# A change to a kernel

A Trainium2 kernel in raw Bass. Each change is traced through the code before it is run; then its result is given, and at the end why.

## The inputs

From the reference program:

~~~python
kernel_name = 'mk_conv_seq_d1_conv_nhwc128_r2_e515cf'
_drawn_inputs = setup_inputs
def setup_inputs(seed: int=0):
    np.random.seed(seed)
    _w = jnp.asarray
    def _rec_inputs():
        import jax
        import jax.numpy as jnp
        _gk = jax.random.key(seed)
        x = -0.0002928 + 1 * jax.random.normal(jax.random.fold_in(_gk, 1), (8, 32, 32, 64), jnp.float32)
        return x
    x = _rec_inputs()
    def _L0_conv_setup():
        import jax, jax.numpy as jnp
        import numpy as np
        GROUPS = 8
        EPS = 1e-05
        def group_norm(x, gamma, beta):
            B, H, W, C = x.shape
            g = GROUPS
            xg = x.reshape(B, H, W, g, C // g)
            mean = jnp.mean(xg, axis=(1, 2, 4), keepdims=True)
            var = jnp.var(xg, axis=(1, 2, 4), keepdims=True)
            xg = (xg - mean) / jnp.sqrt(var + EPS)
            return gamma * xg.reshape(B, H, W, C) + beta
        key = jax.random.key(seed)
        ks = jax.random.split(key, 6)
        B, H, W, C = (8, 32, 32, 64)
        s = 1.0 / np.sqrt(C)
        return {'x': jax.random.normal(ks[0], (B, H, W, C), jnp.float32), 'gamma': jnp.ones((C,), jnp.float32), 'beta': jnp.zeros((C,), jnp.float32), 'wq': jax.random.normal(ks[1], (C, C), jnp.float32) * s, 'bq': jnp.zeros((C,), jnp.float32), 'wk': jax.random.normal(ks[2], (C, C), jnp.float32) * s, 'bk': jnp.zeros((C,), jnp.float32), 'wv': jax.random.normal(ks[3], (C, C), jnp.float32) * s, 'bv': jnp.zeros((C,), jnp.float32), 'wp': jax.random.normal(ks[4], (C, C), jnp.float32) * s, 'bp': jnp.zeros((C,), jnp.float32)}
    _L0_conv_all = _L0_conv_setup()
    _L0_conv_in = {k: v for k, v in _L0_conv_all.items() if k in ('gamma', 'beta', 'wq', 'bq', 'wk', 'bk', 'wv', 'bv', 'wp', 'bp')}
    del _L0_conv_all
    return {'x': x, 'L0_conv_gamma': _L0_conv_in['gamma'], 'L0_conv_beta': _L0_conv_in['beta'], 'L0_conv_wq': _L0_conv_in['wq'], 'L0_conv_bq': _L0_conv_in['bq'], 'L0_conv_wk': _L0_conv_in['wk'], 'L0_conv_bk': _L0_conv_in['bk'], 'L0_conv_wv': _L0_conv_in['wv'], 'L0_conv_bv': _L0_conv_in['bv'], 'L0_conv_wp': _L0_conv_in['wp'], 'L0_conv_bp': _L0_conv_in['bp']}
def setup_inputs(seed=0):
    import zlib
    import numpy as np
    out = dict(_drawn_inputs(seed))
    spreads = {'L0_conv_gamma': (1.0, 0.2),
     'L0_conv_beta': (0.0, 0.1),
     'L0_conv_bq': (0.0, 0.562),
     'L0_conv_bk': (0.0, 0.8),
     'L0_conv_bv': (0.0, 0.1),
     'L0_conv_bp': (0.0, 0.1)}
    factors = {}
    for name, (base, spread) in spreads.items():
        noise = np.random.default_rng([zlib.crc32(name.encode()), seed]).standard_normal(out[name].shape)
        drawn = base * np.exp(spread * noise) if base else spread * noise
        out[name] = jnp.asarray(drawn.astype(out[name].dtype))
    for name, factor in factors.items():
        out[name] = (out[name] * factor).astype(out[name].dtype)
    return out
~~~

## The kernel

This version passes the check below. Parts that the changes do not touch are left out, as marked.

~~~python
import numpy as np
import concourse.bass as bass
from concourse import mybir
from contextlib import ExitStack
def attention_block(nc, x, bp, beta, packed_in, x_turned, out):
    fp32 = mybir.dt.float32
    fp32r = mybir.dt.float32r
    ALU = mybir.AluOpType
    ACT = mybir.ActivationFunctionType
    AX = mybir.AxisListType
    BATCH, HEIGHT, WIDTH, C = x.shape
    PIXELS = HEIGHT * WIDTH
    P = 128
    T = PIXELS // P
    HALF = PIXELS // 2
    PAIRS = T // 2
    DEN_TILES = 4
    ROWS = P // DEN_TILES
    SCALE = float(C) ** -0.5
    EPS = 1e-5
    RING = 3
    SUMS = T - 1
    DMA = 16
    COLUMNS = 5
    CONSTS = 2 * P + COLUMNS
    x_nat = x.rearrange("b h w c -> b (h w) c").rearrange("b (p t) c -> b p (t c)", p=P)
    out_nat = out.rearrange("b h w c -> b (h w) c").rearrange("b (p t) c -> b p (t c)", p=P)
    def in_all_partitions(v):
        return v.rearrange("(o c) -> o c", o=1).to_broadcast([P, C])
    ctx = ExitStack()
    with ctx:
        def sb(name, shape, dt=fp32):
            return ctx.enter_context(nc.sbuf_tensor(name, shape, dt))
        def ps(name, shape):
            return ctx.enter_context(nc.psum_tensor(name, shape, fp32))
        def sem(name):
            return ctx.enter_context(nc.semaphore(name))
# ... lines 38 to 61 left out
        residual = [sb(f"residual{z}", [P, T * C]) for z in range(BATCH)]
# ... lines 63 to 69 left out
        inv_den = sb("inv_den", [P, BATCH, T])
# ... lines 71 to 88 left out
        y_out = [sb(f"y_out{u}", [P, T * C]) for u in range(2)]
        scores = [ps(f"scores{u}", [P, PIXELS]) for u in range(2)]
# ... lines 91 to 98 left out
        max_placed = [sem(f"max_placed{u}") for u in range(2)]
        y_stored = [sem(f"y_stored{u}") for u in range(2)]
# ... lines 101 to 103 left out
        guard_done = sem("guard_done")
# ... lines 105 to 139 left out
        q_first_lo_done = sem("q_first_lo_done")
        q_lo_done = sem("q_lo_done")
        k_first_hi_done = sem("k_first_hi_done")
        k_hi_done = sem("k_hi_done")
        keys_done = sem("keys_done")
        first_step_done = sem("first_step_done")
        step_done = sem("step_done")
        first_lo_done = sem("first_lo_done")
        step_hi_done = sem("step_hi_done")
        step_lo_done = sem("step_lo_done")
        chunk_made = sem("chunk_made")
        max_done = sem("max_done")
        maxT_made = sem("maxT_made")
        maxT_copied = sem("maxT_copied")
        scores_made = sem("scores_made")
        exp_done = sem("exp_done")
        pv_done = sem("pv_done")
        attn_copied = sem("attn_copied")
        sum_done = sem("sum_done")
        last_sum_done = sem("last_sum_done")
        den_made = sem("den_made")
        den_copied = sem("den_copied")
        den_turned = sem("den_turned")
        inv_done = sem("inv_done")
        w_vp_s_done = sem("w_vp_s_done")
        y_made = sem("y_made")
        y_mul_done = sem("y_mul_done")
        y_done = sem("y_done")
        def pixels(ap):
            return ap.rearrange("p (t c) -> p t c", t=T)
        def per_channel(ap):
            return ap.unsqueeze(1).to_broadcast([P, T, C])
        def exists(b):
            return b < BATCH
        def flip_of(b, i):
            return (i + 1) % 2 if b == 0 else i % 2
        MEAN_ROW = slice(2 * P, 2 * P + C)
        GAIN_ROW = slice(2 * P + C, 3 * P)
        FIRST_GAIN_ROW = slice(3 * P, 3 * P + C)
        BIAS_ROW = slice(3 * P + C, 4 * P)
        LAST = BATCH - 1
        block = ctx.enter_context(nc.Block())
        @block.sync
        def _(sp):
            def load_turned(z):
                sp.dma_start(x_T[z][:, :], x_turned[z]).then_inc(xT_loaded[z], DMA)
            def load_x(z):
                sp.dma_start(values[z][:, :], x_nat[z]).then_inc(x_loaded[z], DMA)
            def place_max(p):
                sp.wait_ge(maxT_copied, p)
                if p <= 2:
                    sp.wait_ge(rows_cleared, 2)
                else:
                    sp.wait_ge(scores_made, T * (p - 1))
                for row in (0, C):
                    sp.dma_start(max_rows[p % 2][row:row + 1, :].bitcast(fp32).rearrange("o (t q) -> o t q", t=T),
                                 max_T[p % 2][:, :].bitcast(fp32)).then_inc(max_placed[p % 2], DMA)
            def store(b):
                sp.wait_ge(y_done, b + 1)
                sp.dma_start(out_nat[b], y_out[b % 2][:, :]).then_inc(y_stored[b % 2], DMA)
            load_turned(0)
            sp.dma_start(packed[:, 0:CONSTS], packed_in[:, 0:CONSTS]).then_inc(consts_loaded, DMA)
            load_turned(1)
            sp.dma_start(packed[:, CONSTS:], packed_in[:, CONSTS:]).then_inc(weights_loaded, DMA)
            for of, to in ((bp, bp_all), (beta, beta_all)):
                sp.dma_start(to[:, :], in_all_partitions(of)).then_inc(rows_loaded, DMA)
            load_x(0)
            load_turned(2)
            load_x(1)
            for z in range(3, BATCH):
                load_turned(z)
                load_x(z - 1)
            load_x(LAST)
            for b in range(LAST):
                place_max(b + 1)
                if b > 0:
                    store(b - 1)
            store(LAST - 1)
            for h in range(2):
                half = slice(h * HALF // 2, (h + 1) * HALF // 2)
                sp.wait_ge(y_done, LAST + PAIRS * (h + 1))
                sp.dma_start(out_nat[LAST][:, half], y_out[LAST % 2][:, half]).then_inc(last_stored, DMA)
            sp.wait_ge(y_stored[0], DMA * (BATCH // 2))
            sp.wait_ge(y_stored[1], DMA * (BATCH // 2 - 1))
            sp.wait_ge(last_stored, 2 * DMA)
        @block.gpsimd
        def _(pool):
            def rstd_of(z):
                pool.wait_ge(var_eps_done, z + 1)
                nc.gpsimd.tensor_tensor(rstd[:, z:z + 1], var_eps[:, z:z + 1], minus_half[:, :],
                                        ALU.pow).then_inc(rstd_done, 1)
            def first_steps(s):
                pool.wait_ge(keys_done, s + 1)
                nc.gpsimd.tensor_tensor(step[s][:, :], keys[s][:, P:HALF], keys[s][:, 0:HALF - P],
                                        ALU.subtract).then_inc(first_step_done, 1)
            def split_first(s):
                if s == 0:
                    pool.wait_ge(k_first_hi_done, 1)
                    pool.wait_ge(keys_done, 1)
                else:
                    pool.wait_ge(k_hi_done, s)
                if s >= RING:
                    pool.wait_ge(scores_made, T * (s - RING + 1))
                nc.gpsimd.tensor_tensor(first_lo[s % RING][:, :], keys[s % 2][:, 0:P],
                                        k_hi[s % RING][:, 0:P].bitcast(fp32), ALU.subtract).then_inc(first_lo_done, 1)
            def split_step(s):
                pool.wait_ge(step_hi_done, s + 1)
                nc.gpsimd.tensor_tensor(step_lo[s % RING][:, :], step[s % 2][:, :],
                                        step_hi[s % RING][:, :].bitcast(fp32), ALU.subtract).then_inc(step_lo_done, 1)
            def sum_probs(b, i):
                if i == 1:
                    pool.wait_ge(exp_done, T * b + 2)
                    if b >= 2:
                        pool.wait_ge(den_made, b - 1)
                    so_far = probs[0]
                else:
                    pool.wait_ge(exp_done, T * b + i + 1)
                    pool.wait_ge(sum_done, SUMS * b + i - 1)
                    so_far = prob_sum[b % 2]
                nc.gpsimd.tensor_tensor(prob_sum[b % 2][:, :], so_far[:, :], probs[i][:, :],
                                        ALU.add).then_inc(sum_done, 1)
            nc.gpsimd.memset(minus_half[:, :], -0.5).then_inc(half_done, 1)
            pool.wait_ge(half_done, 1)
            nc.gpsimd.memset(max_rows[0][:, :].bitcast(fp32), 0.0).then_inc(rows_cleared, 1)
            nc.gpsimd.memset(max_rows[1][:, :].bitcast(fp32), 0.0).then_inc(rows_cleared, 1)
            rstd_of(0)
            pool.wait_ge(rows_loaded, 2 * DMA)
            nc.gpsimd.tensor_tensor(beta_bp[:, :], beta_all[:, :], bp_all[:, :], ALU.add).then_inc(beta_bp_done, 1)
            rstd_of(1)
            first_steps(0)
# ... lines 270 to 291 left out
        def _(act):
            def sum_turned(z):
                act.wait_ge(xT_loaded[z], DMA)
                if z > 1:
                    act.wait_ge(sum_T_done, z - 1)
                nc.scalar.activation(unused[0][:, :], x_T[z][:, :], ACT.Copy,
                                     accum_out=sum_T[:, z:z + 1]).then_inc(sum_T_done, 1)
            def copy_mean(z):
                act.wait_ge(mean_made, z + 1)
                if z == 3:
                    act.wait_ge(var_eps_done, z)
                if z > 3:
                    act.wait_ge(den_made, z - 3)
                nc.scalar.copy(minus_mean[:, z:z + 1], misc[:, 2 * P:2 * P + 1]).then_inc(mean_done, 1)
            def sum_squares(z):
                if z < 2:
                    act.wait_ge(first_mean_done, z + 1)
                else:
                    act.wait_ge(mean_done, z - 1)
                if z > 0:
                    act.wait_ge(squares_done, z)
                nc.scalar.activation(unused[1][:, :], x_T[z][:, :], ACT.Square, bias=minus_mean[:, z:z + 1],
                                     accum_out=square_sum[:, z:z + 1]).then_inc(squares_done, 1)
            def gain_of(s):
                act.wait_ge(rstd_done, s + 1)
                nc.scalar.activation(gain_col[:, s:s + 1], rstd[:, s:s + 1], ACT.Identity,
                                     scale=gamma_col).then_inc(gain_done, 1)
            def round_q(s, x_half, made_in):
                half = slice(x_half * HALF, (x_half + 1) * HALF)
                if x_half == 0:
                    act.wait_ge(q_made, s + 1)
                nc.scalar.activation(q_hi[s % RING][:, half], made_in, ACT.Identity,
                                     bias=bias_q[:, 0:1]).then_inc(q_hi_done, 1)
            def copy_keys(s, made_in):
                act.wait_ge(k_made, s + 1)
                if s == 0:
                    act.wait_ge(k_first_hi_done, 1)
                if s >= 2:
                    act.wait_ge(first_lo_done, s - 1)
                nc.scalar.activation(keys[s % 2][:, :], made_in, ACT.Identity,
                                     bias=bias_k[:, 0:1]).then_inc(keys_done, 1)
            def round_k(s):
                act.wait_ge(keys_done, s + 1)
                nc.scalar.copy(k_hi[s % RING][:, :], keys[s % 2][:, :]).then_inc(k_hi_done, 1)
            def round_step(s):
                if s < 2:
                    act.wait_ge(first_step_done, s + 1)
                else:
                    act.wait_ge(step_done, s - 1)
                nc.scalar.copy(step_hi[s % RING][:, :], step[s % 2][:, :]).then_inc(step_hi_done, 1)
            def exp_tile(b, i):
                act.wait_ge(scores_made, T * b + i + 1)
                if b > 0:
                    act.wait_ge(pv_done, T * (b - 1) + i + 1)
                    act.wait_ge(sum_done, SUMS * (b - 1) + max(i, 1))
                nc.scalar.activation(probs[i][:, :], scores[flip_of(b, i)][:, :], ACT.Exp,
                                     scale=SCALE).then_inc(exp_done, 1)
            def copy_attn(b):
                act.wait_ge(pv_done, T * b + T)
                if b >= 2:
                    act.wait_ge(y_made, b - 1)
                nc.scalar.copy(attn_T[b % 2][:, :], attn[:, :]).then_inc(attn_copied, 1)
            def copy_den(b, made_in):
                act.wait_ge(den_made, b + 1)
                if b >= 2:
                    act.wait_ge(den_turned, b - 1)
                nc.scalar.copy(den_rows[b % 2][:, :], made_in[:, 0:PIXELS // DEN_TILES]).then_inc(den_copied, 1)
            def scale_w_vp(b):
                if b >= 2:
                    act.wait_ge(y_made, b - 1)
                if b == 0:
                    act.wait_ge(first_gain_done, 1)
                else:
                    act.wait_ge(gain_done, b)
                nc.scalar.activation(w_vp_s[b % 2][:, :], w_vp[:, :], ACT.Identity,
                                     scale=gain_col[:, b:b + 1]).then_inc(w_vp_s_done, 1)
            act.wait_ge(ones_done, 1)
            nc.scalar.activation(table_use[:, :], ones[:, 0:1], ACT.Exp)
            act.wait_ge(consts_loaded, DMA)
            nc.scalar.activation(minus_identity[:, :], identity, ACT.Identity, scale=-1.0).then_inc(minus_identity_done, 1)
            sum_squares(0)
            sum_turned(1)
# ... lines 374 to 397 left out
            nc.scalar.activation(xn[1][:, :], centred_T[:, :], ACT.Identity,
                                 scale=gain_col[:, 1:2]).then_inc(second_xn_done, 1)
            round_step(0)
            sum_turned(2)
# ... lines 402 to 407 left out
            for b in range(BATCH):
# ... lines 409 to 421 left out
                if exists(z):
                    copy_mean(z)
                if b == LAST:
                    scale_w_vp(b - 1)
                if b > 0:
                    copy_den(b - 1, misc)
                exp_tile(b, 4)
                if b == 0:
                    gain_of(s)
                if exists(z):
                    sum_squares(z)
                exp_tile(b, 5)
                if 0 < b < LAST:
                    scale_w_vp(b - 1)
                exp_tile(b, 6)
                exp_tile(b, 7)
                if exists(s):
                    round_q(s, 0, scores[1][:, 0:HALF])
                    copy_keys(s, scores[0][:, 0:HALF])
                    round_q(s, 1, scores[1][:, HALF:PIXELS])
                    round_k(s)
                    round_step(s)
            scale_w_vp(LAST)
            copy_den(LAST, wide)
            act.wait_ge(pv_done, T * BATCH)
            for h in range(2):
                half = slice(h * HALF // 2, (h + 1) * HALF // 2)
                nc.scalar.copy(attn_T[LAST % 2][:, half], attn[:, half]).then_inc(attn_copied, 1)
        @block.vector
        def _(dve):
            def add_eps(z, minus_variance):
                dve.wait_ge(var_made, z + 1)
                if z >= 3:
                    dve.wait_ge(maxT_made, z - 2)
                nc.vector.tensor_scalar(var_eps[:, z:z + 1], minus_variance, -1.0, EPS, ALU.mult,
                                        ALU.add).then_inc(var_eps_done, 1)
            def normalise(s):
                dve.wait_ge(gain_done, s)
                dve.wait_ge(mean_done, s - 1)
                dve.wait_ge(q_made, s - 1)
                dve.wait_ge(k_made, s - 1)
                nc.vector.tensor_scalar(xn[s % 2][:, :], x_T[s][:, :], minus_mean[:, s:s + 1], gain_col[:, s:s + 1],
                                        ALU.add, ALU.mult).then_inc(xn_done, 1)
            def centre(s):
                dve.wait_ge(x_loaded[s], DMA)
                if s == 0:
                    dve.wait_ge(first_mean_row_made, 1)
                else:
                    dve.wait_ge(rows_made, s)
                    if s >= 2:
                        dve.wait_ge(den_turned, s - 1)
                nc.vector.tensor_tensor(pixels(values[s][:, :]), pixels(values[s][:, :]), per_channel(misc[:, MEAN_ROW]),
                                        ALU.add).then_inc(centred_done, 1)
            def scale(s):
                dve.wait_ge(rows_made, max(s, 1))
                dve.wait_ge(centred_done, s + 1)
                gain_row = misc[:, FIRST_GAIN_ROW if s == 0 else GAIN_ROW]
                nc.vector.tensor_tensor(pixels(residual[s][:, :]), pixels(values[s][:, :]), per_channel(gain_row),
                                        ALU.mult).then_inc(scaled_done, 1)
            def add_bias(s):
                dve.wait_ge(scaled_done, s + 1)
                nc.vector.tensor_tensor(pixels(residual[s][:, :]), pixels(residual[s][:, :]),
                                        per_channel(misc[:, BIAS_ROW]), ALU.add).then_inc(residual_done, 1)
            def split_q(s, x_half, made_in):
                half = slice(x_half * HALF, (x_half + 1) * HALF)
                dve.wait_ge(q_hi_done, 2 * s + x_half + 1)
                nc.vector.scalar_tensor_tensor(q_lo[s % RING][:, half], made_in, bias_q[:, 0:1],
                                               q_hi[s % RING][:, half].bitcast(fp32), ALU.add,
                                               ALU.subtract).then_inc(q_lo_done, 1)
            def key_steps(s):
                dve.wait_ge(keys_done, s + 1)
                dve.wait_ge(step_lo_done, s - 1)
                nc.vector.scalar_tensor_tensor(step[s % 2][:, :], scores[0][:, P:HALF], bias_k[:, 0:1],
                                               keys[s % 2][:, 0:HALF - P], ALU.add,
                                               ALU.subtract).then_inc(step_done, 1)
            def reduce_chunk(p, j, made_in):
                if not exists(p):
                    return
                dve.wait_ge(chunk_made, T * p + j + 1)
                nc.vector.reduce_max(chunk_max[:, p, j:j + 1], made_in[:, :], AX.X).then_inc(max_done, 1)
            def copy_maxT(p):
                dve.wait_ge(maxT_made, p)
                if p >= 3:
                    dve.wait_ge(max_placed[p % 2], 2 * DMA * ((p - 1) // 2))
                nc.vector.tensor_copy(max_T[p % 2][:, :], misc[0:T, 0:P]).then_inc(maxT_copied, 1)
            def invert(b, made_in):
                dve.wait_ge(den_turned, b + 1)
                turned = made_in[:, 0:2 * P:ROWS].rearrange("p (k a c) -> p k a c", k=2, a=2)
                nc.vector.reciprocal(inv_den[:, b, :].rearrange("p (c k a) -> p k a c", c=2, k=2),
                                     turned).then_inc(inv_done, 1)
            def divide(b):
                dve.wait_ge(y_made, b + 1)
                dve.wait_ge(inv_done, b + 1)
                nc.vector.tensor_tensor(pixels(misc[:, :]), pixels(misc[:, :]),
                                        inv_den[:, b, :].unsqueeze(2).to_broadcast([P, T, C]),
                                        ALU.mult).then_inc(y_mul_done, 1)
            def finish(b):
                dve.wait_ge(y_mul_done, b + 1)
                dve.wait_ge(residual_done, b + 1)
                if b >= 2:
                    dve.wait_ge(y_stored[b % 2], DMA * (b // 2))
                nc.vector.tensor_tensor(y_out[b % 2][:, :], misc[:, :], residual[b][:, :],
                                        ALU.add).then_inc(y_done, 1)
            def sum_last(b, i):
                if i == 1:
                    dve.wait_ge(exp_done, T * b + 2)
                    dve.wait_ge(den_made, b - 1)
                    so_far = probs[0]
                else:
                    dve.wait_ge(exp_done, T * b + i + 1)
                    dve.wait_ge(last_sum_done, i - 1)
                    so_far = prob_sum[b % 2]
                nc.vector.tensor_tensor(prob_sum[b % 2][:, :], so_far[:, :], probs[i][:, :],
                                        ALU.add).then_inc(last_sum_done, 1)
            nc.vector.memset(ones[:, :], 1.0).then_inc(ones_done, 1)
            nc.vector.memset(minus_ones[:, :], -1.0).then_inc(minus_done, 1)
            nc.vector.memset(w_vp[:, :], 0.0).then_inc(zeros_done, 1)
            dve.wait_ge(minus_done, 1)
            nc.vector.tensor_copy(guard[:, :], minus_ones[:, :]).then_inc(guard_done, 1)
            dve.wait_ge(xT_loaded[0], DMA)
            nc.vector.reduce_sum(sum_T[:, 0:1], x_T[0][:, :], AX.X).then_inc(first_sum_done, 1)
            dve.wait_ge(mean_made, 1)
            nc.vector.tensor_copy(minus_mean[:, 0:1], attn[:, 0:1]).then_inc(first_mean_done, 1)
            add_eps(0, attn[:, 1:2])
            dve.wait_ge(consts_loaded, DMA)
            dve.wait_ge(rstd_done, 1)
            nc.vector.tensor_tensor(gain_col[:, 0:1], rstd[:, 0:1], gamma_col, ALU.mult).then_inc(first_gain_done, 1)
            dve.wait_ge(first_mean_done, 1)
            dve.wait_ge(first_gain_done, 1)
            nc.vector.tensor_scalar(xn[0][:, :], x_T[0][:, :], minus_mean[:, 0:1], gain_col[:, 0:1],
                                    ALU.add, ALU.mult).then_inc(first_xn_done, 1)
            dve.wait_ge(mean_made, 2)
            dve.wait_ge(biases_made, 1)
            nc.vector.tensor_copy(minus_mean[:, 1:2], wide[:, HALF + 2:HALF + 3]).then_inc(first_mean_done, 1)
            nc.vector.tensor_tensor(bias_q[:, :], wide[:, HALF:HALF + 1], bq_col, ALU.add).then_inc(bias_qk_done, 1)
            nc.vector.tensor_tensor(bias_k[:, :], wide[:, HALF + 1:HALF + 2], bk_col, ALU.add).then_inc(bias_qk_done, 1)
            dve.wait_ge(beta_bp_done, 1)
            dve.wait_ge(bias_out_made, 1)
            nc.vector.tensor_tensor(bias_out[:, :], wide[:, P:P + C], beta_bp[:, :], ALU.add).then_inc(bias_out_done, 1)
            dve.wait_ge(bias_qk_done, 2)
            dve.wait_ge(k_made, 1)
            nc.vector.tensor_scalar(k_hi[0][:, :], attn[:, :], bias_k[:, 0:1], None, ALU.add).then_inc(k_first_hi_done, 1)
            centre(0)
            add_eps(1, wide[:, HALF + 3:HALF + 4])
# ... lines 566 to 570 left out
            for b in range(LAST):
# ... lines 572 to 591 left out
                if b == 0:
                    scale(0)
                reduce_chunk(p, 5, wide)
                if b == 0:
                    add_bias(0)
                scale(p)
                reduce_chunk(p, 6, wide)
                add_bias(p)
                reduce_chunk(p, 7, wide)
                if exists(z):
                    add_eps(z, misc[:, 2 * P:2 * P + 1])
                copy_maxT(p)
                if exists(s):
                    split_q(s, 0, scores[1][:, 0:HALF])
                    key_steps(s)
                    split_q(s, 1, scores[1][:, HALF:PIXELS])
            b = LAST
            divide(b - 2)
            finish(b - 2)
            for i in range(1, 5):
                sum_last(b, i)
            invert(b - 1, misc)
            for i in range(5, T):
                sum_last(b, i)
            divide(b - 1)
            finish(b - 1)
            invert(b, wide[:, HALF:PIXELS])
            dve.wait_ge(inv_done, BATCH)
            dve.wait_ge(residual_done, BATCH)
            dve.wait_ge(y_stored[b % 2], DMA * (b // 2))
            for t in range(T):
                h, k = divmod(t, PAIRS)
                dve.wait_ge(y_made, b + 1 + h)
                nc.vector.scalar_tensor_tensor(y_out[b % 2][:, t * C:(t + 1) * C],
                                               scores[0][:, h * HALF + k * C:h * HALF + (k + 1) * C], inv_den[:, b, t:t + 1],
                                               residual[b][:, t * C:(t + 1) * C], ALU.mult, ALU.add).then_inc(y_done, 1)
        @block.tensor
        def _(pe):
            def column_halves():
                return slice(0, C), slice(C, P)
            def group_mean(z, to):
                for cols in column_halves():
                    product = nc.tensor.matmul(to[cols, :], minus_mean_of_group[:, cols], sum_T[:, z:z + 1], start=True,
                                               stop=True)
                product.then_inc(mean_made, 1)
            def group_variance(z, to):
                for cols in column_halves():
                    product = nc.tensor.matmul(to[cols, :], minus_mean_of_group[:, cols], square_sum[:, z:z + 1],
                                               start=True, stop=True)
                product.then_inc(var_made, 1)
            def in_row(col, to):
                return nc.tensor.matmul(to, col.to_broadcast([C, P]), identity[0:C, 0:C], start=True, stop=True)
            def rows_of(p):
                if p == 1:
                    in_row(gain_col[0:C, 0:1], misc[:, FIRST_GAIN_ROW])
                in_row(minus_mean[0:C, p:p + 1], misc[:, MEAN_ROW])
                in_row(gain_col[0:C, p:p + 1], misc[:, GAIN_ROW])
                nc.tensor.matmul(misc[:, BIAS_ROW], identity[0:C, 0:1].to_broadcast([C, P]), bias_out[0:C, :], start=True,
                                 stop=True).then_inc(rows_made, 1)
            def project_k(s, to):
                for cols in column_halves():
                    product = nc.tensor.matmul(to[cols, :], wk2[:, cols], xn[s % 2][:, :], start=True, stop=True)
                product.then_inc(k_made, 1)
            def project_q(s, to):
                for x_half in range(2):
                    rows = slice(x_half * C, (x_half + 1) * C)
                    product = nc.tensor.matmul(to[x_half], wq2[rows, :], xn[s % 2][rows, :], start=True, stop=True)
                product.then_inc(q_made, 1)
            def max_chunk(p, j, to):
                chunk = slice(j * P, (j + 1) * P)
                for r in range(2):
                    rows, half = slice(r * C, (r + 1) * C), slice(r * HALF, (r + 1) * HALF)
                    product = nc.tensor.matmul(to[:, half], q_hi[p % RING][rows, chunk], k_hi[p % RING][rows, :],
                                               start=True, stop=True)
                product.then_inc(chunk_made, 1)
            def next_max_chunk(p, j):
                if not exists(p):
                    return
                if j == 0:
                    pe.wait_ge(q_hi_done, 2 * p + 2)
                    pe.wait_ge(k_hi_done, p)
                pe.wait_ge(max_done, T * p + j)
                max_chunk(p, j, wide)
            def transpose_max(p):
                pe.wait_ge(max_done, T * p + T)
                nc.tensor.matmul(misc[0:T, 0:P], chunk_max[:, p, :], identity, start=True,
                                 stop=True).then_inc(maxT_made, 1)
            def score_terms(b, i, terms, final):
                tt, flip = i // 2, flip_of(b, i)
                u = b % RING
                for x_half, r, term in [(x, x ^ flip, term) for term in terms for x in range(2)]:
                    rows, half = slice(r * C, (r + 1) * C), slice(x_half * HALF, (x_half + 1) * HALF)
                    queries = (q_hi[u], q_hi[u], q_lo[u], max_rows[b % 2])[term]
                    if tt == 0:
                        weights = (k_hi[u][rows, 0:P], first_lo[u][rows, :], k_hi[u][rows, 0:P], guard[rows, :])[term]
                    else:
                        tile = slice((tt - 1) * P, tt * P)
                        weights = (step_hi[u][rows, tile], step_lo[u][rows, tile], step_hi[u][rows, tile])[term]
                    product = nc.tensor.matmul(scores[flip][:, half], weights, queries[rows, half],
                                               start=(tt == 0 and term == 0), stop=(final and term == terms[-1]),
                                               skip_group_check=True)
                if final:
                    product.then_inc(scores_made, 1)
            def subtract_first_max(i, chunks):
                for j in chunks:
                    pe.wait_ge(max_done, j + 1)
                    product = nc.tensor.matmul(scores[flip_of(0, i)][:, j * P:(j + 1) * P],
                                               chunk_max[:, 0, j:j + 1].to_broadcast([P, P]), minus_identity[:, :],
                                               start=False, stop=(j == T - 1), skip_group_check=True)
                    if j == T - 1:
                        product.then_inc(scores_made, 1)
            def buffer_free(b, i):
                p = b + 1
                if i >= 2:
                    pe.wait_ge(exp_done, T * b + i - 1)
                elif b == 1:
                    pe.wait_ge(exp_done, T)
                else:
                    pe.wait_ge(exp_done, T * b + i - 1)
                if i == 0 and exists(p):
                    pe.wait_ge(keys_done, p + 1)
                    pe.wait_ge(step_done, p - 1)
                if i == 1 and exists(p):
                    pe.wait_ge(q_lo_done, 2 * p)
            def first_tiles(b):
                pe.wait_ge(first_lo_done, b + 1)
                pe.wait_ge(q_lo_done, 2 * b)
                if b == 1:
                    pe.wait_ge(guard_done, 1)
                buffer_free(b, 0)
                score_terms(b, 0, (0, 1, 2), False)
                pe.wait_ge(max_placed[b % 2], 2 * DMA * ((b + 1) // 2))
                score_terms(b, 0, (3,), True)
                buffer_free(b, 1)
                score_terms(b, 1, (0, 1, 2, 3), True)
            def next_tile(b, i):
                if i == 2:
                    pe.wait_ge(step_lo_done, b + 1)
                buffer_free(b, i)
                score_terms(b, i, (0, 1, 2), True)
            def weigh_values(b, i):
                tt, flip = i // 2, flip_of(b, i)
                pe.wait_ge(exp_done, T * b + i + 1)
                if i == 0:
                    pe.wait_ge(centred_done, b + 1)
                    if b > 0:
                        pe.wait_ge(attn_copied, b)
                    else:
                        pe.wait_ge(q_lo_done, 1)
                for x_half in range(2):
                    t = 2 * tt + (x_half ^ flip)
                    product = nc.tensor.matmul(attn[x_half * C:(x_half + 1) * C, :], values[b][:, t * C:(t + 1) * C],
                                               probs[i][:, x_half * HALF:(x_half + 1) * HALF], start=(i == 0),
                                               stop=(i == T - 1), skip_group_check=True)
                product.then_inc(pv_done, 1)
            def denominators(b, term, to):
                n = PIXELS // DEN_TILES
                for g in range(DEN_TILES):
                    product = nc.tensor.matmul(to[g * ROWS:(g + 1) * ROWS, 0:n], ones[:, 0:ROWS],
                                               term[:, g * n:(g + 1) * n], start=True, stop=True)
                product.then_inc(den_made, 1)
            def turn_denominators(b, to):
                pe.wait_ge(den_copied, b + 1)
                for k in range(2):
                    turned = nc.tensor.transpose(to[:, k * P:(k + 1) * P], den_rows[b % 2][:, k * P:(k + 1) * P], identity)
                turned.then_inc(den_turned, 1)
            def project_outcome(b):
                pe.wait_ge(attn_copied, b + 1)
                pe.wait_ge(w_vp_s_done, b + 1)
                for tt in range(PAIRS):
                    for cols in column_halves():
                        queries = slice(tt * P + cols.start, tt * P + cols.stop)
                        product = nc.tensor.matmul(misc[cols, tt * P:(tt + 1) * P], attn_T[b % 2][:, queries],
                                                   w_vp_s[b % 2][:, :], start=True, stop=True)
                product.then_inc(y_made, 1)
            def keep_warm(to, products):
                for _ in range(products):
                    nc.tensor.matmul(to[:, 0:P], ones[:, :], ones[:, :], start=True, stop=True)
            pe.wait_ge(ones_done, 1)
            keep_warm(scores[1], 6)
            pe.wait_ge(consts_loaded, DMA)
            pe.wait_ge(first_sum_done, 1)
            group_mean(0, attn[:, 0:1])
# ... lines 775 to 779 left out
            group_variance(0, attn[:, 1:2])
            pe.wait_ge(weights_loaded, DMA)
            for rows in column_halves():
                nc.tensor.matmul(wide[rows, 0:C], w_v_turned, w_p, start=True, stop=True)
            nc.tensor.matmul(wide[:, HALF:HALF + 1], wq2[0:C, :], beta_col[0:C, :], start=True, stop=True)
            nc.tensor.matmul(wide[:, HALF + 1:HALF + 2], wk2, beta_col, start=True, stop=True).then_inc(biases_made, 1)
            pe.wait_ge(sum_T_done, 1)
            group_mean(1, wide[:, HALF + 2:HALF + 3])
            pe.wait_ge(w_vp_done, 2)
            nc.tensor.matmul(wide[:, P:P + C], beta_col[0:C, :].to_broadcast([C, P]), w_vp[0:C, 0:C], start=True, stop=False)
            nc.tensor.matmul(wide[:, P:P + C], bv_col[0:C, :].to_broadcast([C, P]), w_p, start=False,
                             stop=True).then_inc(bias_out_made, 1)
            pe.wait_ge(var_eps_done, 1)
            pe.wait_ge(first_xn_done, 1)
# ... lines 794 to 811 left out
            pe.wait_ge(max_done, 3)
            max_chunk(0, 4, scores[0])
            pe.wait_ge(max_done, 4)
            max_chunk(0, 5, wide)
            pe.wait_ge(second_xn_done, 1)
            pe.wait_ge(keys_done, 1)
            project_k(1, attn[:, :])
            pe.wait_ge(max_done, 5)
            max_chunk(0, 6, scores[0])
            pe.wait_ge(q_first_done, 2)
            pe.wait_ge(q_first_lo_done, 2)
            pe.wait_ge(first_lo_done, 1)
            score_terms(0, 0, (0, 1, 2), False)
            pe.wait_ge(sum_T_done, 2)
            pe.wait_ge(centred_done, 1)
            group_mean(2, misc[:, 2 * P:2 * P + 1])
            pe.wait_ge(max_done, 6)
            max_chunk(0, 7, wide)
            pe.wait_ge(keys_done, 2)
            pe.wait_ge(mean_done, 1)
            project_q(1, (attn[:, :], misc[:, :]))
            pe.wait_ge(minus_identity_done, 1)
            subtract_first_max(0, range(0, 8))
            score_terms(0, 1, (0, 1, 2), False)
            next_max_chunk(1, 0)
            subtract_first_max(1, range(0, 8))
            for b in range(LAST):
                p, s, z = b + 1, b + 2, b + 3
                if b > 0:
                    next_max_chunk(p, 0)
                    first_tiles(b)
                next_max_chunk(p, 1)
                next_tile(b, 2)
                next_tile(b, 3)
                next_max_chunk(p, 2)
                weigh_values(b, 0)
                weigh_values(b, 1)
                if b == 0:
                    pe.wait_ge(q_lo_done, 2)
                elif b == 1:
                    pe.wait_ge(var_eps_done, 4)
                    pe.wait_ge(maxT_copied, 1)
                else:
                    pe.wait_ge(y_done, b - 1)
                if exists(z):
                    pe.wait_ge(sum_T_done, z)
                    group_mean(z, misc[:, 2 * P:2 * P + 1])
                if b == 0:
                    pe.wait_ge(squares_done, 3)
                    group_variance(2, misc[:, 2 * P + 1:2 * P + 2])
                if b > 0:
                    pe.wait_ge(sum_done, SUMS * b)
                    denominators(b - 1, prob_sum[(b - 1) % 2], misc)
                next_max_chunk(p, 3)
                next_tile(b, 4)
# ... lines 867 to 869 left out
                    pe.wait_ge(mean_done, z - 1)
                if b == 0:
                    pe.wait_ge(bias_out_done, 1)
                    pe.wait_ge(var_eps_done, 3)
                else:
                    pe.wait_ge(den_copied, b)
                pe.wait_ge(gain_done, p)
                rows_of(p)
                if b > 0:
                    turn_denominators(b - 1, misc)
                weigh_values(b, 2)
                weigh_values(b, 3)
                next_max_chunk(p, 5)
                next_tile(b, 6)
                next_tile(b, 7)
                next_max_chunk(p, 6)
                weigh_values(b, 4)
                weigh_values(b, 5)
                next_max_chunk(p, 7)
                if exists(s):
                    pe.wait_ge(xn_done, s - 1)
                    pe.wait_ge(exp_done, T * b + T)
                    project_q(s, (scores[1][:, 0:HALF], scores[1][:, HALF:PIXELS]))
                    project_k(s, scores[0][:, 0:HALF])
                pe.wait_ge(residual_done, p + 1)
                if b > 0:
                    pe.wait_ge(inv_done, b)
                if exists(z):
                    pe.wait_ge(squares_done, z + 1)
                    group_variance(z, misc[:, 2 * P:2 * P + 1])
                transpose_max(p)
                weigh_values(b, 6)
                weigh_values(b, 7)
                if b > 0:
                    pe.wait_ge(maxT_copied, p)
                    if exists(z):
                        pe.wait_ge(var_eps_done, z + 1)
                    project_outcome(b - 1)
            b = LAST
            first_tiles(b)
            next_tile(b, 2)
            next_tile(b, 3)
            weigh_values(b, 0)
            pe.wait_ge(y_done, b - 1)
            pe.wait_ge(sum_done, SUMS * b)
            denominators(b - 1, prob_sum[(b - 1) % 2], misc)
            next_tile(b, 4)
            next_tile(b, 5)
            weigh_values(b, 1)
            weigh_values(b, 2)
            turn_denominators(b - 1, misc)
            next_tile(b, 6)
            next_tile(b, 7)
            weigh_values(b, 3)
            weigh_values(b, 4)
            weigh_values(b, 5)
            pe.wait_ge(inv_done, b)
            project_outcome(b - 1)
            pe.wait_ge(last_sum_done, SUMS)
            denominators(b, prob_sum[b % 2], wide)
            weigh_values(b, 6)
            weigh_values(b, 7)
            turn_denominators(b, wide[:, HALF:PIXELS])
            pe.wait_ge(w_vp_s_done, b + 1)
            for h in range(2):
                pe.wait_ge(attn_copied, b + 1 + h)
                for k in range(2):
                    tt = 2 * h + k
                    product = nc.tensor.matmul(scores[0][:, h * HALF + k * P:h * HALF + (k + 1) * P],
                                               attn_T[b % 2][:, tt * P:(tt + 1) * P], w_vp_s[b % 2][:, :], start=True,
                                               stop=True)
                product.then_inc(y_made, 1)
def kernel(**inputs):
    import numpy as _np
    import concourse.bacc as _bacc
    from concourse import mybir as _mybir
    from concourse.bass_utils import run_bass_kernel_spmd as _run
    nc = _bacc.Bacc("TRN2", target_bir_lowering=False, num_devices=1)
    of = {name.removeprefix("L0_conv_"): _np.ascontiguousarray(a) for name, a in inputs.items()}
    channels = of["x"].shape[-1]
    identity = _np.eye(2 * channels, dtype=_np.float32)
    wq_four = _np.concatenate([_np.concatenate([of["wq"], of["wq"]], axis=1)] * 2)
    nothing = _np.zeros_like(of["wk"])
    wk_blocks = _np.concatenate([_np.concatenate([of["wk"], nothing], axis=1),
                                 _np.concatenate([nothing, of["wk"]], axis=1)])
    group = _np.arange(2 * channels) % channels // 8
    share = -1.0 / (of["x"].shape[1] * of["x"].shape[2] * 8)
    minus_mean_of_group = _np.where(group[:, None] == group[None, :], share, 0.0).astype(_np.float32)
    turned = _np.concatenate([of["wv"].T, of["wp"]], axis=1)
    columns = [_np.concatenate([of[name], of[name]])[:, None] for name in ("gamma", "beta", "bq", "bk", "bv")]
    of["packed"] = _np.concatenate([identity, minus_mean_of_group] + columns
                                   + [wq_four, wk_blocks, _np.concatenate([turned, turned])], axis=1)
    images, pixels = of["x"].shape[0], of["x"].shape[1] * of["x"].shape[2]
    of["x_turned"] = _np.ascontiguousarray(
        of["x"].reshape(images, 2 * channels, pixels // (4 * channels), 2, channels).transpose(0, 3, 4, 2, 1)
    ).reshape(images, 2 * channels, pixels // 2)
    arrays, args = {}, []
    for name in ("x", "bp", "beta", "packed", "x_turned"):
        arrays[f"in_{name}_dram"] = of[name]
        args.append(nc.dram_tensor(f"in_{name}_dram", of[name].shape, _mybir.dt.from_np(of[name].dtype),
                                   kind="ExternalInput").ap())
    shape = of["x"].shape
    out = nc.dram_tensor("out_0_dram", shape, _mybir.dt.float32, kind="ExternalOutput").ap()
    attention_block(nc, *args, out)
    r = _run(nc, [arrays], core_ids=[0])
    return r.results[0]["out_0_dram"]
~~~

## The check

Each version is built for the chip and then run in the instruction-level simulator with its race detector on. The run must end, and the outputs must be finite and agree with the reference within bounds. A version can fail by a data race, a semaphore race, a deadlock, NaN or inf, wrong values, a read of memory that it has not written, or a refusal by the build. The simulator fills memory that was never written with NaN and refuses most reads of bytes that still belong to an earlier tile.

## Change 1, to the kernel above

~~~diff
--- before.py
+++ after.py
@@ -165,6 +165,8 @@
         y_made = sem("y_made")
         y_mul_done = sem("y_mul_done")
         y_done = sem("y_done")
+        y_scaled = sem("y_scaled")
+        last_y_made = sem("last_y_made")
         def pixels(ap):
             return ap.rearrange("p (t c) -> p t c", t=T)
         def per_channel(ap):
@@ -173,6 +175,8 @@
             return b < BATCH
         def flip_of(b, i):
             return (i + 1) % 2 if b == 0 else i % 2
+        def last_outcome(tt):
+            return scores[tt // 2][:, tt % 2 * HALF:tt % 2 * HALF + P]
         MEAN_ROW = slice(2 * P, 2 * P + C)
         GAIN_ROW = slice(2 * P + C, 3 * P)
         FIRST_GAIN_ROW = slice(3 * P, 3 * P + C)
@@ -447,6 +451,13 @@
             for h in range(2):
                 half = slice(h * HALF // 2, (h + 1) * HALF // 2)
                 nc.scalar.copy(attn_T[LAST % 2][:, half], attn[:, half]).then_inc(attn_copied, 1)
+            act.wait_ge(inv_done, BATCH)
+            act.wait_ge(y_stored[LAST % 2], DMA * (LAST // 2))
+            for t in range(PAIRS, T):
+                act.wait_ge(last_y_made, t // 2 + 1)
+                nc.scalar.activation(y_out[LAST % 2][:, t * C:(t + 1) * C],
+                                     last_outcome(t // 2)[:, t % 2 * C:(t % 2 + 1) * C],
+                                     ACT.Identity, scale=inv_den[:, LAST, t:t + 1]).then_inc(y_scaled, 1)
         @block.vector
         def _(dve):
             def add_eps(z, minus_variance):
@@ -619,12 +630,15 @@
             dve.wait_ge(inv_done, BATCH)
             dve.wait_ge(residual_done, BATCH)
             dve.wait_ge(y_stored[b % 2], DMA * (b // 2))
-            for t in range(T):
-                h, k = divmod(t, PAIRS)
-                dve.wait_ge(y_made, b + 1 + h)
+            for t in range(PAIRS):
+                dve.wait_ge(last_y_made, t // 2 + 1)
                 nc.vector.scalar_tensor_tensor(y_out[b % 2][:, t * C:(t + 1) * C],
-                                               scores[0][:, h * HALF + k * C:h * HALF + (k + 1) * C], inv_den[:, b, t:t + 1],
+                                               last_outcome(t // 2)[:, t % 2 * C:(t % 2 + 1) * C], inv_den[:, b, t:t + 1],
                                                residual[b][:, t * C:(t + 1) * C], ALU.mult, ALU.add).then_inc(y_done, 1)
+            late = slice(PAIRS * C, T * C)
+            dve.wait_ge(y_scaled, T - PAIRS)
+            nc.vector.tensor_tensor(y_out[b % 2][:, late], y_out[b % 2][:, late], residual[b][:, late],
+                                    ALU.add).then_inc(y_done, PAIRS)
         @block.tensor
         def _(pe):
             def column_halves():
@@ -713,17 +727,18 @@
                     pe.wait_ge(step_done, p - 1)
                 if i == 1 and exists(p):
                     pe.wait_ge(q_lo_done, 2 * p)
-            def first_tiles(b):
-                pe.wait_ge(first_lo_done, b + 1)
-                pe.wait_ge(q_lo_done, 2 * b)
-                if b == 1:
-                    pe.wait_ge(guard_done, 1)
-                buffer_free(b, 0)
-                score_terms(b, 0, (0, 1, 2), False)
-                pe.wait_ge(max_placed[b % 2], 2 * DMA * ((b + 1) // 2))
-                score_terms(b, 0, (3,), True)
-                buffer_free(b, 1)
-                score_terms(b, 1, (0, 1, 2, 3), True)
+            def start_tile(b, i):
+                if i == 0:
+                    pe.wait_ge(first_lo_done, b + 1)
+                    pe.wait_ge(q_lo_done, 2 * b)
+                buffer_free(b, i)
+                score_terms(b, i, (0, 1, 2), False)
+            def subtract_max(b, i):
+                if i == 0:
+                    if b == 1:
+                        pe.wait_ge(guard_done, 1)
+                    pe.wait_ge(max_placed[b % 2], 2 * DMA * ((b + 1) // 2))
+                score_terms(b, i, (3,), True)
             def next_tile(b, i):
                 if i == 2:
                     pe.wait_ge(step_lo_done, b + 1)
@@ -839,7 +854,9 @@
                 p, s, z = b + 1, b + 2, b + 3
                 if b > 0:
                     next_max_chunk(p, 0)
-                    first_tiles(b)
+                    for i in range(2):
+                        start_tile(b, i)
+                        subtract_max(b, i)
                 next_max_chunk(p, 1)
                 next_tile(b, 2)
                 next_tile(b, 3)
@@ -891,6 +908,9 @@
                     pe.wait_ge(exp_done, T * b + T)
                     project_q(s, (scores[1][:, 0:HALF], scores[1][:, HALF:PIXELS]))
                     project_k(s, scores[0][:, 0:HALF])
+                if p == LAST:
+                    start_tile(p, 0)
+                    start_tile(p, 1)
                 pe.wait_ge(residual_done, p + 1)
                 if b > 0:
                     pe.wait_ge(inv_done, b)
@@ -906,7 +926,8 @@
                         pe.wait_ge(var_eps_done, z + 1)
                     project_outcome(b - 1)
             b = LAST
-            first_tiles(b)
+            subtract_max(b, 0)
+            subtract_max(b, 1)
             next_tile(b, 2)
             next_tile(b, 3)
             weigh_values(b, 0)
@@ -935,10 +956,10 @@
                 pe.wait_ge(attn_copied, b + 1 + h)
                 for k in range(2):
                     tt = 2 * h + k
-                    product = nc.tensor.matmul(scores[0][:, h * HALF + k * P:h * HALF + (k + 1) * P],
+                    product = nc.tensor.matmul(last_outcome(tt),
                                                attn_T[b % 2][:, tt * P:(tt + 1) * P], w_vp_s[b % 2][:, :], start=True,
                                                stop=True)
-                product.then_inc(y_made, 1)
+                    product.then_inc(last_y_made, 1)
 def kernel(**inputs):
     import numpy as _np
     import concourse.bacc as _bacc
~~~

### Trace

1. Hunks in order.
 - New semaphores `y_scaled` and `last_y_made`.
 - New helper `last_outcome(tt)`: a 128-column slice of `scores[tt // 2]` at column 0 or 512.
 - ACT tail: four activations for t = 4..7, reading `scores[1]` and `inv_den`, writing `y_out[1]`, incrementing `y_scaled`.
 - DVE tail: per-tile loop cut to t = 0..3, then one `tensor_tensor` over `late` with `then_inc(y_done, PAIRS)`.
 - PE: `first_tiles` split into `start_tile` and `subtract_max`; the loop calls both in turn.
 - PE, b = 6 (`p == LAST`): `start_tile(7, 0)` and `start_tile(7, 1)` move ahead of `transpose_max(7)`.
 - PE after the loop: only `subtract_max` for i = 0, 1.
 - PE tail: output goes to `last_outcome(tt)`, and `last_y_made` is raised once per tt instead of `y_made` once per half.

2. Split helper, b = 1..6. The old order was first_lo and q_lo waits, guard for b = 1, buffer_free 0, terms 0-2, max_placed, term 3, buffer_free 1, terms 0-3. The new order is the same, except that the guard wait now sits just before term 3, the only term whose weights are `guard`. Tile 1 is issued as (0,1,2) then (3,). `start` depends on `tt == 0 and term == 0`, so it is set once for each half. `scores_made` still rises only on the final call. Every wait of the removed function survives.

3. Early start at b = 6: are the score buffers free? T = 8, and `flip_of(7,0)` = 0 and `flip_of(7,1)` = 1. `buffer_free(7,0)` waits `exp_done` >= 55, the completion of exp (6,6), which read `scores[0]`. `buffer_free(7,1)` waits 56, exp (6,7), which read `scores[1]`. s = 8 does not exist, so no projection, `round_q`, `copy_keys` or `key_steps` uses either buffer in this trip. Printed `max_chunk` calls in the loop go to `wide`. Free.

4. Are the operands of image 7 ready at that point? u = 7 % 3 = 1. `first_lo_done` >= 8 covers `split_first(7)`, which itself waited `k_hi_done` 7. `q_lo_done` >= 14 covers two splits for each of s = 1..7, each of which followed its `q_hi_done`. All these are made by work from trip b = 5 (s = 7). The pool's loop body is among the left-out lines; its printed functions for those operands wait only on k_hi, keys and scores_made 40, all earlier.

5. Can the early wait hang PE? exp (6,7) needs `scores_made` 56 (`next_tile(6,7)`, already issued), `pv_done` 48 and `sum_done` 42; the last two belong to image 5 and were needed by `denominators(5)` in this trip. ACT work before it, `copy_den(5)` and `scale_w_vp(5)`, waits `den_made` 6 and `y_made` 4, also behind PE. None waits for `transpose_max(7)` or `project_outcome(5)`. No cycle there.

6. Now the open accumulation: do other matmuls disturb it before term 3? Between the two come `transpose_max(7)` and `project_outcome(5)` on `misc`, and `weigh_values(6, 6..7)` on `attn`. `scores` tensors are 1024 fp32 = two banks each. The Trainium skill's PSUM page says a start clears bits only in the bank it writes; those are other banks. The sums survive. Exp (7,0) waits `scores_made` 57, raised only by `subtract_max(7,0)`, so no early read.

7. Max rows: `subtract_max(7,0)` waits `max_placed[1]` >= 2*16*4 = 128; p = 1, 3, 5, 7 give 4 * 32 = 128. `place_max(7)` needs `maxT_copied` 7, which needs `transpose_max(7)`, issued before `subtract_max`. Its other wait, `scores_made` 48, is met already. The chain ends.

8. Tail layout. tt = 0: `scores[0]` columns 0..127; tt = 1: `scores[0]` 512..639; tt = 2 and 3: the same in `scores[1]`. Four separate banks. Old column of tile t was h*512 + k*64, with tt = t // 2 and inner offset (t % 2)*64; the new read uses exactly these. t = 0 reads tt 0 at 0; t = 5 reads tt 2 at 64; t = 7 reads tt 3 at 64. Consistent.

9. Tail overwrite: before tt = 0, PE has issued `weigh_values(7,7)` after `exp_done` 64, so both exps (7,6) and (7,7) have completed. `attn_copied` 8 and 9 gate the halves of `attn_T`: seven copies plus two. Does an engine read a bank being written? DVE waits `last_y_made` 1,1,2,2 and ACT 3,3,4,4; each reads a bank whose only matmul finished, while PE writes another. DVE holds `scores[0]`, ACT `scores[1]`. No bank is shared at once.

10. Retired `y_made` counts: it now ends at 7. Remaining waits are `divide(6)` at 7, and `scale_w_vp(7)` and `copy_attn` at 6 or below. None needs 8 or 9.

11. ACT writes to `y_out[1]`: `y_stored[1]` >= 48 is three stores (images 1, 3, 5), and store 5 followed `finish(5)`. `inv_done` 8 covers `inv_den[:, 7, :]`. Does that wait block the tail? `invert(7)` needs `den_turned` 8, from `copy_den(7)`, earlier on ACT, and PE turns before its `attn_copied` waits. The activation form, fp32 PSUM in, SBUF out, pointer scale, is legal for ScalarE.

12. DVE late add: waits `y_scaled` 4, all four ACT writes to columns 256..511, and `residual_done` 8 was waited. Value is outcome * inv_den + residual, the same formula. In place over an identical pattern, disjoint from the 0..255 tiles.

13. Counting `y_done`: 7 + 4 = 11 for SP's first half, whose bytes 0..255 DVE wrote; 11 + 4 = 15 for the second. Does an increment of 4 on a VectorE instruction stand? The Trainium skill gives compute semaphores an increment of 1, against 16 for DMA; it does not state that a larger step is refused, and `then_inc` takes a value. All increments come from DVE in its order, so no wait is met by a different set. This remains the one unsettled point.

14. Weighing. Orders, counts and banks close. The riskiest new access is `start_tile(7, 1)` overwriting `scores[1]` early; `pe.wait_ge(exp_done, T * b + i - 1)` closes it at 56. The residual doubt is the step of 4 on `y_done`. The forecast is a pass.

Verdict before the run: it passes the check (chance of passing: 87 in 100).

### Result

The version passed the check. It also gave the right result on a Trainium2 chip.

## Why change 1 passed

A near version failed with a data race:

~~~text
PsumBankConflict: PSUM bank conflict (core 0): DVE READ(scores0) and the earlier PE WRITE(scores0) both use PSUM bank 0, partitions 0-31, and nothing orders them: the earlier instruction is PE instruction #898 and engine DVE is only synchronized with PE instructions through #897.
Prior Instruction I-2587 :  PE Matmult out=[dt.float32@scores0_set+128:[[1024, 128], [1, 128]]] in=[dt.float32@w_vp_s1_set:[[128, 128], [1, 128]], dt.float32@attn_T1_set+128:[[512, 128], [1, 128]]] start_tensor_calc=True stop_tensor_calc=True tile_size=(128, 128) tile_position=(0, 0)  update:S[last_y_made]++1
[cut]
~~~

From that version to this one:

~~~diff
--- before.py
+++ after.py
@@ -176,4 +176,6 @@
         def flip_of(b, i):
             return (i + 1) % 2 if b == 0 else i % 2
+        def last_outcome(tt):
+            return scores[tt // 2][:, tt % 2 * HALF:tt % 2 * HALF + P]
         MEAN_ROW = slice(2 * P, 2 * P + C)
         GAIN_ROW = slice(2 * P + C, 3 * P)
@@ -451,8 +453,9 @@
                 nc.scalar.copy(attn_T[LAST % 2][:, half], attn[:, half]).then_inc(attn_copied, 1)
             act.wait_ge(inv_done, BATCH)
+            act.wait_ge(y_stored[LAST % 2], DMA * (LAST // 2))
             for t in range(PAIRS, T):
                 act.wait_ge(last_y_made, t // 2 + 1)
                 nc.scalar.activation(y_out[LAST % 2][:, t * C:(t + 1) * C],
-                                     scores[0][:, t // PAIRS * HALF + t % PAIRS * C:t // PAIRS * HALF + (t % PAIRS + 1) * C],
+                                     last_outcome(t // 2)[:, t % 2 * C:(t % 2 + 1) * C],
                                      ACT.Identity, scale=inv_den[:, LAST, t:t + 1]).then_inc(y_scaled, 1)
         @block.vector
@@ -629,8 +632,7 @@
             dve.wait_ge(y_stored[b % 2], DMA * (b // 2))
             for t in range(PAIRS):
-                h, k = divmod(t, PAIRS)
                 dve.wait_ge(last_y_made, t // 2 + 1)
                 nc.vector.scalar_tensor_tensor(y_out[b % 2][:, t * C:(t + 1) * C],
-                                               scores[0][:, h * HALF + k * C:h * HALF + (k + 1) * C], inv_den[:, b, t:t + 1],
+                                               last_outcome(t // 2)[:, t % 2 * C:(t % 2 + 1) * C], inv_den[:, b, t:t + 1],
                                                residual[b][:, t * C:(t + 1) * C], ALU.mult, ALU.add).then_inc(y_done, 1)
             late = slice(PAIRS * C, T * C)
@@ -955,5 +957,5 @@
                 for k in range(2):
                     tt = 2 * h + k
-                    product = nc.tensor.matmul(scores[0][:, h * HALF + k * P:h * HALF + (k + 1) * P],
+                    product = nc.tensor.matmul(last_outcome(tt),
                                                attn_T[b % 2][:, tt * P:(tt + 1) * P], w_vp_s[b % 2][:, :], start=True,
                                                stop=True)
~~~

The tail is where it could most easily have broken. The change raises `last_y_made` once per `tt`, so readers start after one matmul while PE goes on to the next. That is safe only if the next matmul writes another bank.

The line that keeps it right is `return scores[tt // 2][:, tt % 2 * HALF:tt % 2 * HALF + P]`. HALF is 512 fp32 columns, 2 KiB, one bank. The four outcomes therefore start four different banks: columns 0 and 512 of `scores[0]`, then 0 and 512 of `scores[1]`. DVE reads the first two, ACT the last two, each after its own count.

The near version wrote `scores[0][:, h * HALF + k * P:h * HALF + (k + 1) * P]`. With h = 0, tt = 0 and tt = 1 lay at columns 0 and 128 of one bank. The message shows that pair: the matmul writing `scores0_set+128` against a DVE read of `scores0`, both in bank 0. DVE was synchronized through PE #897, and #898 was the +128 write; the reader is likely t = 0 or 1, after count 1. Disjoint columns do not help: the Trainium skill's PSUM page states that two engines in one bank and quadrant at once collide, whatever the address.

The near version also lacked ACT's `y_stored` wait; the message says nothing of it.

The trace in hindsight. The forecast was right. Steps 8 and 9 decided it: four separate banks, one matmul each, counts 1,1,2,2 and 3,3,4,4. The result settles step 13's open doubt: `then_inc(y_done, PAIRS)` with 4 is accepted, and 7 + 4 = 11 and 11 + 4 = 15 hold.

Step 14 misplaces the risk in naming "The riskiest new access is `start_tile(7, 1)`": the near version broke at the tail's bank reads, closed by `last_outcome`. Recounted and sound: `exp_done` 55 and 56, `max_placed` 4 * 32 = 128, `y_stored` 16 * 3 = 48, `q_lo_done` 14.

Step 4 rested partly on the pool's left-out loop body.

Two details are false but change no verdict. Step 5 says that `denominators(5)` needed both `pv_done` 48 and `sum_done` 42, but PE waits only `sum_done` 42 before it; `pv_done` 48 comes from `weigh_values(5, 7)`, which PE issued in the trip before. Step 13 calls SP's first half "bytes 0..255", but `half` counts fp32 columns 0..255.

To carry over. When a PSUM hand-over is split into finer counts, check that the producer's next matmuls, unless they wait for the reader, write a different bank or quadrant from the one the reader has just been released to read, since disjoint columns of one bank and quadrant still conflict.
